# A change to a kernel

A Trainium2 kernel in raw Bass. Each change is traced through the code before it is run; then its result is given, and at the end why.

## The inputs

The reference program's inputs, by name, type and shape:

~~~text
x: float32 [32, 256, 128]
adj: float32 [32, 256, 256]
L0_gnn_w_se: float32 [3, 128]
L0_gnn_b_se: float32 [3]
L0_gnn_conv1_w: float32 [128, 128, 1]
L0_gnn_bn1_g: float32 [128]
L0_gnn_bn1_b: float32 [128]
L0_gnn_bn1_m: float32 [128]
L0_gnn_bn1_v: float32 [128]
L0_gnn_conv2_w: float32 [128, 128, 17]
L0_gnn_bn2_g: float32 [128]
L0_gnn_bn2_b: float32 [128]
L0_gnn_bn2_m: float32 [128]
L0_gnn_bn2_v: float32 [128]
L0_gnn_w_msg: float32 [128, 128]
L0_gnn_b_msg: float32 [128]
L0_gnn_w_ih: float32 [384, 256]
L0_gnn_b_ih: float32 [384]
L0_gnn_w_hh: float32 [384, 128]
L0_gnn_b_hh: float32 [384]
L0_ffn_gate_w: float32 [128, 16]
L0_ffn_gate_b: float32 [16]
L0_ffn_w1: float32 [16, 128, 256]
L0_ffn_w2: float32 [16, 128, 256]
L0_ffn_w3: float32 [16, 256, 128]
L1_gnn_W_t: float32 [128, 128]
L1_gnn_b_t: float32 [128]
L1_gnn_W_h: float32 [128, 128]
L1_gnn_theta: float32 [128, 128]
L1_ffn_gate_w: float32 [128, 8]
L1_ffn_gate_b: float32 [8]
L1_ffn_w1: float32 [8, 128, 512]
L1_ffn_b1: float32 [8, 512]
L1_ffn_w2: float32 [8, 512, 128]
L1_ffn_b2: float32 [8, 128]
L2_gnn_W_rel: float32 [128, 128]
L2_gnn_b_rel: float32 [128]
L2_gnn_W_root: float32 [128, 128]
L2_gnn_ln_gamma: float32 [128]
L2_gnn_ln_beta: float32 [128]
L2_ffn_W_fx: float32 [512, 128]
L2_ffn_b_fx: float32 [512]
L2_ffn_W_x: float32 [512, 128]
L2_ffn_b_x: float32 [512]
L2_ffn_W_slice: float32 [64, 64]
L2_ffn_b_slice: float32 [64]
L2_ffn_temperature: float32 [1, 8, 1, 1]
L2_ffn_hy_in_w: float32 [1168, 512]
L2_ffn_hy_conv_w: float32 [640, 3]
L2_ffn_hy_conv_b: float32 [640]
L2_ffn_hy_dt_bias: float32 [8]
L2_ffn_hy_A_log: float32 [8]
L2_ffn_hy_D: float32 [8]
L2_ffn_hy_fcD_w: float32 [8, 512]
L2_ffn_hy_norm_w: float32 [512]
L2_ffn_hy_out_w: float32 [512, 512]
L2_ffn_out_w: float32 [128, 512]
L2_ffn_out_b: float32 [128]
L3_gnn_Wq: float32 [128, 128]
L3_gnn_Wk: float32 [128, 128]
L3_gnn_Wv: float32 [128, 128]
L3_gnn_Wo: float32 [128, 128]
L3_gnn_bo: float32 [128]
L3_ffn_ln1_w: float32 [128]
L3_ffn_ln2_w: float32 [128]
L3_ffn_wq: float32 [128, 128]
L3_ffn_wk: float32 [64, 128]
L3_ffn_wv: float32 [64, 128]
L3_ffn_wo: float32 [128, 128]
L3_ffn_router_w: float32 [8, 128]
L3_ffn_w1: float32 [8, 341, 128]
L3_ffn_w2: float32 [8, 128, 341]
L3_ffn_w3: float32 [8, 341, 128]
~~~

## The kernel

This version passes the check below. Parts that the changes do not touch are left out, as marked.

~~~python
from contextlib import ExitStack
import numpy as np
import concourse.bass as bass
from concourse import mybir
F32 = mybir.dt.float32
F32R = mybir.dt.float32r
BF16 = mybir.dt.bfloat16
I32 = mybir.dt.int32
U32 = mybir.dt.uint32
ALU = mybir.AluOpType
ACT = mybir.ActivationFunctionType
AX = mybir.AxisListType
ds = bass.ds
P = 128
D = 128
# ... lines 16 to 22 left out
def every_turn(eng, body, count=TURNS, begin=1):
# ... lines 24 to 34 left out
class Layout:
    def __init__(self, **fields):
        self.at, self.cols = {}, 0
        for name, (rows, cols) in fields.items():
            self.at[name] = (self.cols, rows, cols)
            self.cols += cols
    def view(self, region, name):
        c, rows, cols = self.at[name]
        return region[0:rows, c:c + cols]
    def pack(self, arrays):
        out = np.zeros((P, self.cols), np.float32)
        for name, (c, rows, cols) in self.at.items():
            out[0:rows, c:c + cols] = np.reshape(arrays[name], (rows, cols))
        return out
LAYOUT = {}
# ... lines 50 to 55 left out
def begin_phase(nc, c, name, nxt):
    s = {k: c.sem(f"{name}_{k}") for k in ("merged", "var_eps", "rstd")}
    k = c.order.index(name)
    with nc.Block() as block:
        @block.sync
        def _(sp):
            if nxt:
                sp.dma_start(c.block[nxt], c.dram[nxt]).then_inc(c.w_ready[nxt], 16)
            sp.wait_ge(c.w_ready[name], 16)
# ... lines 65 to 72 left out
def rsqrt(v, c, sem):
    y, part = c.rstd, c.between
    then(v, v.tensor_scalar(part[:].bitcast(U32), c.var_eps[:].bitcast(U32), 1, None, ALU.logical_shift_right), sem, 1)
    then(v, v.tensor_scalar(y[:].bitcast(U32), part[:].bitcast(U32), -1.0, float(0x5F3759DF), ALU.mult, ALU.add), sem, 2)
    n = 2
    for _ in range(4):
        then(v, v.scalar_tensor_tensor(part[:], y[:], -0.5, y[:], ALU.mult, ALU.mult), sem, n + 1)
        then(v, v.tensor_tensor(part[:], part[:], c.var_eps[:], ALU.mult), sem, n + 2)
        then(v, v.scalar_tensor_tensor(y[:], part[:], 1.5, y[:], ALU.add, ALU.mult), sem, n + 3)
# ... lines 82 to 85 left out
        ins = v.tensor_scalar(h[:, k, :], c.src[:, t, :], c.rstd[:, ds(t, 1)], c.shift[:, ds(t, 1)],
                              ALU.mult, ALU.add)
# ... lines 88 to 92 left out
        ins = v.bn_stats(c.ST[:, ds(turn * TT + k, 1), :], c.xs[:, k, :])
# ... lines 94 to 107 left out
def wait_past(eng, sem, value):
    if not isinstance(value, int) or value > 0:
        eng.wait_ge(sem, value)
# ... lines 111 to 114 left out
def phase_gnn0(nc, c):
# ... lines 116 to 121 left out
    with ExitStack() as ctx:
        def sb(name, shape):
            return ctx.enter_context(nc.sbuf_tensor("g0_" + name, shape, F32))
        def sem(name):
            return c.sem("g0_" + name)
# ... lines 127 to 144 left out
        B = c.bank
# ... lines 146 to 162 left out
        with nc.Block() as block:
# ... lines 164 to 187 left out
            def _(v):
# ... lines 189 to 220 left out
                def turn(t, par, first, last):
                    second = isinstance(t, int) and t == 1
                    before = None if first else counted(v, t)
# ... lines 224 to 288 left out
            def _(a):
                def evac_hT(t, par):
                    a.wait_ge(hT_ps, t + 1)
                    a.activation(hT[par][:], B[0][:], ACT.Copy).then_inc(hT_ready, 1)
                a.wait_ge(consts, 2)
                evac_hT(0, 0)
                def turn(t, par, first, last):
# ... lines 296 to 309 left out
                    a.activation(sqT, B[4][0:3, :], ACT.Square, bias=w["b_se"]).then_inc(s_ready, 1)
# ... lines 311 to 320 left out
                    a.activation(nmp[:], B[3][:], ACT.Copy).then_inc(nmp_ready, 1)
                    a.wait_ge(xpre_ready, t + 1)
                    a.activation(xconv[:], q[:], ACT.Relu, bias=shift2).then_inc(xconv_ready, 1)
# ... lines 324 to 326 left out
                    a.activation(B[5][:], B[5][:], ACT.Tanh, bias=rz_half[:, 0:1], scale=0.5).then_inc(r_ready, 1)
                    a.wait_ge(z_ps, t + 1)
                    a.activation(B[6][:], B[6][:], ACT.Tanh, bias=rz_half[:, 1:2], scale=0.5).then_inc(z_ready, 1)
                    a.wait_ge(npre_ready, t + 1)
                    a.activation(B[7][:], e[:], ACT.Tanh, bias=w["b_ih"][:, 2:3]).then_inc(n_ready, 1)
# ... lines 332 to 336 left out
            def _(pe):
# ... lines 338 to 349 left out
                def turn(t, par, first, last):
# ... lines 351 to 408 left out
                    for gate, done in ((0, r_ps), (2, n_ps), (1, z_ps)):
                        mm(B[5 + gate][:], w_ih[:, 0, gate, :], xconv[:], start=False, stop=True).then_inc(done, 1)
                every_turn(pe, turn)
                to_tokens(TURNS - 1)
                route.tensor_rank(pe, TURNS - 2)
                route.tensor_hT(pe, TURNS - 1, 1)
                route.tensor_logits(pe, TURNS - 1)
                route.tensor_rank(pe, TURNS - 1)
class Experts:
    def __init__(self, count, hidden, top, gated, eps=0.0, capacity=None):
        self.count, self.hidden, self.top, self.gated = count, hidden, top, gated
        self.eps, self.capacity = eps, capacity
        self.chunks = -(-hidden // P)
        self.tiles = top * TILES + count
# ... lines 423 to 429 stand in the diff
    "ffn3": Experts(8, 341, 2, True, eps=1e-9),
}
FLT_MAX = 3.4028234e38
TOKENS = TILES * P
ROW = D + 4
REGION = 2 * TOKENS
NOWHERE = float(1 << 22)
def moe_fields(m):
# ... lines 438 to 444 stand in the diff
    w = {n: L.view(c.block[name], n) for n in L.at}
    r = c.moe
    moe_table(nc, c, name, m, w, r)
    moe_experts(nc, c, name, m, w, r)
    moe_combine(nc, c, name, m, w, r)
def moe_state(nc, c, name, m, r, ctx):
    def sb(n, shape, dt=F32):
        return ctx.enter_context(nc.sbuf_tensor(f"{name}_{n}", shape, dt))
    r.gate = [sb(f"gate{k}", [P, TILES]) for k in range(m.top)]
    r.used = sb("used", [P, m.count])
    r.ones, r.upto = sb("ones", [P, P]), sb("upto", [P, P])
    r.ones16, r.upto16 = sb("ones16", [P, P], BF16), sb("upto16", [P, P], BF16)
    r.experts, r.offsets = sb("experts", [1, m.tiles // 4], I32), sb("offsets", [1, m.tiles], I32)
    r.pad_at, r.pad = sb("pad_at", [1, m.count], I32), sb("pad", [P, ROW])
    r.tile_order = sb("tile_order", [P, m.tiles])
    r.padded = c.dma_sem[name, "padded", 0]
class Route:
    def __init__(self, nc, c, name, r, ctx, rows_bank, logits_bank, rank_bank, in_phase=True):
# ... lines 463 to 468 left out
        E = m.count
        def sb(n, shape, dt=F32):
            return ctx.enter_context(nc.sbuf_tensor(f"{name}_r_{n}", shape, dt))
        def sem(n):
            return c.sem(f"{name}_r_{n}")
# ... lines 474 to 503 left out
    def vector_begin(self, v):
        v.wait_ge(self.c.w_ready[self.name], 16)
        v.memset(self.r.used[:], 0.0)
        v.memset(self.r.pad[:], 0.0)
        for rows in self.h:
# ... lines 509 to 540 left out
    def vector_first(self, v, t, par, now):
        w = self.w
        v.wait_ge(self.logits_ps, now)
        if "gate_b" in w:
            v.tensor_tensor(self.left[:], self.of_tiles(self.logits_bank), self.experts_(w["gate_b"]), ALU.add).then_inc(self.logits_in, 1)
# ... lines 546 to 554 left out
        first = self.h[par][:, :, D + 1]
# ... lines 556 to 582 left out
    def vector_gates(self, v, t, now):
# ... lines 584 to 588 left out
        if m.top > 1:
# ... lines 590 to 598 left out
            v.tensor_tensor(r.gate[1][:, at], self.second[:], self.pair[:], ALU.mult).then_inc(self.routed, 1)
# ... lines 600 to 602 left out
    def vector_places(self, v, t, par, now):
# ... lines 604 to 611 left out
        if m.capacity:
# ... lines 613 to 618 left out
            v.tensor_tensor(r.gate[0][:, ds(t * TT, TT)], self.den[:], self.kept_f[:], ALU.mult).then_inc(self.routed, 1)
    def pool_begin(self, g):
        r = self.r
        g.memset(r.ones[:], 1.0)
        g.memset(r.upto[:], 1.0).then_inc(self.filled, 1)
        g.wait_ge(self.filled, 1)
        g.affine_select(out=r.upto[:], in_=r.upto[:], compare_op=ALU.is_ge, fill=0.0, base=0,
                        pattern=[[1, P]], channel_multiplier=-1).then_inc(self.filled, 1)
        g.wait_ge(self.filled, 2)
# ... lines 628 to 643 left out
        for par in range(2):
# ... lines 645 to 654 left out
    def scalar_hT(self, a, t):
        a.wait_ge(self.hT_ps, t + 1)
        wait_past(a, self.logits_ps, t)
        if "ln2" in self.w:
            a.activation(self.hT[:], self.rows_bank[:], ACT.Copy, scale=self.w["ln2"]).then_inc(self.hT_ready, 1)
        else:
            a.activation(self.hT[:], self.rows_bank[:], ACT.Copy).then_inc(self.hT_ready, 1)
# ... lines 662 to 681 left out
    def tensor_logits(self, pe, t):
        E = self.m.count
# ... lines 684 to 688 left out
    def tensor_rank(self, pe, t):
        E, r = self.m.count, self.r
# ... lines 691 to 700 left out
def moe_table(nc, c, name, m, w, r):
    E, B = m.count, c.bank
    with ExitStack() as ctx:
        def sb(n, shape, dt=F32):
            return ctx.enter_context(nc.sbuf_tensor(f"{name}_t_{n}", shape, dt))
        def sem(n):
            return c.sem(f"{name}_t_{n}")
        count, room = sb("count", [P, E]), sb("room", [P, E])
        count_i, whole_i = sb("count_i", [P, E], U32), sb("whole_i", [P, E], U32)
        ends = [sb(f"ends{i}", [P, E]) for i in range(2)]
        passed, part = (sb(n, [P, 2, E]) for n in ("passed", "part"))
        expert, number, first, limit, past, local = (sb(n, [P, 2]) for n in "expert number first limit past local".split())
        spread = sb("spread", [P, 4, P])
        packed = sb("packed", [1, m.tiles // 4])
        count_ps, spread_ready, row_ps, step, pads_ready = (sem(n) for n in "count_ps spread_ready row_ps step pads_ready".split())
# ... lines 716 to 719 left out
        with nc.Block() as block:
            @block.tensor
            def _(pe):
                pe.matmul(B[0][:, 0:E], r.ones[:], r.used[:], start=True, stop=True).then_inc(count_ps, 1)
# ... lines 724 to 728 left out
            def _(sp):
                sp.wait_ge(pads_ready, 1)
                for e in range(E):
                    at = sp.value_load(r.pad_at[0:1, e:e + 1], min_val=0, max_val=(E - 1) * REGION + TOKENS)
                    sp.dma_start(c.sorted_rows[ds(at, P), :], r.pad[:]).then_inc(r.padded, 16)
            @block.vector
            def _(v):
# ... lines 736 to 741 left out
                v.tensor_scalar(r.pad_at[:], B[0][0:1, 0:E], 1.0, None, ALU.add).then_inc(pads_ready, 1)
# ... lines 743 to 766 left out
                for k in range(4):
                    col = local if k < 2 else expert
                    ins = v.tensor_scalar(spread[:, k, :], c.ident[:], col[:, k % 2:k % 2 + 1], None, ALU.mult)
                ins.then_inc(spread_ready, 1)
                v.wait_ge(row_ps, 1)
                v.tensor_copy(r.offsets[:], B[1][0:1, 0:m.tiles])
                v.tensor_scalar(r.tile_order[:], B[1][:, 2 * P:2 * P + m.tiles], -1.0, float(E), ALU.mult, ALU.add)
                four = B[1][0:1, 2 * P:2 * P + m.tiles].rearrange("p (q k) -> p q k", k=4)
                done(v.tensor_copy(packed[:], four[:, :, 3]))
                for k in (2, 1, 0):
                    done(v.scalar_tensor_tensor(packed[:], packed[:], float(E), four[:, :, k], ALU.mult, ALU.add))
                v.tensor_copy(r.experts[:], packed[:])
def moe_experts(nc, c, name, m, w, r):
# ... lines 780 to 789 stand in the diff
        def sem(n):
            return c.sem(f"{name}_e_{n}")
        rows_in = [sb(f"rows_in{i}", [P, Q, ROW]) for i in range(2)]
        rows_out = [sb(f"rows_out{i}", [P, Q, D]) for i in range(2)]
# ... lines 794 to 815 stand in the diff
            @block.sync
            def _(sp):
                sp.wait_ge(r.padded, 16 * E)
                def load(q, par, first, last):
                    wait_past(sp, xT_ps, q - 1)
                    wait_past(sp, token_ready, q - 1)
                    for k in range(Q):
                        at = sp.value_load(r.offsets[0:1, ds(q * Q + k, 1)], min_val=0, max_val=(E - 1) * REGION + TOKENS)
                        sp.dma_start(rows_in[par][:, k, :], c.sorted_rows[ds(at, P), :]).then_inc(gathered[par], 16)
                every_turn(sp, load, QUADS)
            @block.gpsimd
# ... lines 827 to 833 stand in the diff
                                             rows_out[par][:, k, :], None).then_inc(scattered[par], 16)
                every_turn(g, scatter, QUADS)
                for par in range(2):
# ... lines 837 to 846 stand in the diff
                    now = counted(v, q + 1)
                    v.tensor_tensor(other[:], rows_in[par][:, :, D + 1], r.tile_order[:, at], ALU.not_equal).then_inc(other_ready, 1)
                    v.wait_ge(other_ready, now)
                    v.scalar_tensor_tensor(other[:], other[:], float(TOKENS), rows_in[par][:, :, D], ALU.mult, ALU.add).then_inc(token_ready, 1)
                    v.wait_ge(token_ready, now)
                    v.tensor_tensor(targets[:, at], other[:], w["spare"][:, at], ALU.min).then_inc(targets_set, 1)
                def results(q, par):
                    experts = [] if m.gated else quad_experts(v, q)
                    wait_past(v, scattered[par], 8 * Q * (q - par))
                    v.wait_ge(targets_set, q + 1)
                    v.tensor_scalar(scatter_at[par][:], targets[:, ds(q * Q, Q)], 0.0, None, ALU.add)
                    v.wait_ge(y_ps, (q + 1) * Q)
                    y = B[6 + par][:].rearrange("p (k d) -> p k d", k=Q)
                    if m.gated:
                        ins = v.tensor_copy(rows_out[par][:], y)
                    else:
                        b2 = w["b2"].rearrange("p (e d) -> p e d", e=E)
                        for k in range(Q):
# ... lines 865 to 886 stand in the diff
            def _(a):
                def evac_xT(q, par):
                    a.wait_ge(xT_ps, q + 1)
                    wait_past(a, h_ps, (q - 1) * Q)
                    if "ln2" in w:
# ... lines 892 to 918 stand in the diff
                    pe.wait_ge(gathered[par], 8 * Q * (q - par) + 16 * Q)
                    wait_past(pe, xT_ready, q)
# ... lines 921 to 955 stand in the diff
                def quad(q, par, first, last):
# ... lines 957 to 975 stand in the diff
        def sb(n, shape, dt=F32):
            return ctx.enter_context(nc.sbuf_tensor(f"{name}_c_{n}", shape, dt))
        def sem(n):
            return c.sem(f"{name}_c_{n}")
        y = [[sb(f"y{i}{k}", [P, TT, D]) for k in range(m.top)] for i in range(2)]
        loaded = [sem(f"loaded{i}") for i in range(2)]
        weighted, summed, used = sem("weighted"), sem("summed"), sem("used")
        if m.capacity:
            finite, instead, lowest = (sb(n, [P, TT, D]) for n in ("finite", "instead", "lowest"))
# ... lines 985 to 1037 left out
def phase_gnn1(nc, c):
# ... lines 1039 to 1041 left out
    B = c.bank
    with ExitStack() as ctx:
        def sb(n, shape, dt=F32):
            return ctx.enter_context(nc.sbuf_tensor(f"g1_{n}", shape, dt))
        def sem(n):
            return c.sem(f"g1_{n}")
# ... lines 1048 to 1050 left out
        one = sb("one", [P, 1])
# ... lines 1052 to 1067 left out
        with nc.Block() as block:
# ... lines 1069 to 1094 left out
            def _(v):
                v.memset(one[:], 1.0).then_inc(one_ready, 1)
# ... lines 1097 to 1115 left out
                def turn(t, par, first, last):
                    second = isinstance(t, int) and t == 1
                    if not first:
                        before = counted(v, t)
# ... lines 1120 to 1157 left out
            def _(a):
                def evac_hT(t, par):
                    a.wait_ge(hT_ps, t + 1)
                    a.activation(hT[par][:], B[0][:], ACT.Copy).then_inc(hT_ready, 1)
                def evac_het(t, par):
                    a.wait_ge(het_ps, t + 1)
                    a.activation(het[par][:], tiles4(B[3][:]), ACT.Copy).then_inc(het_ready, 1)
# ... lines 1165 to 1235 left out
def phase_gnn2(nc, c):
# ... lines 1237 to 1239 left out
    B = c.bank
    def wide(ap):
        return ap[:, None, :].broadcast_to([P, TT, D])
    with ExitStack() as ctx:
        def sb(n, shape, dt=F32):
            return ctx.enter_context(nc.sbuf_tensor(f"g2_{n}", shape, dt))
        def sem(n):
            return c.sem(f"g2_{n}")
        both = [sb(f"both{i}", [P, TT, D]) for i in range(2)]
# ... lines 1249 to 1258 left out
        with nc.Block() as block:
# ... lines 1260 to 1297 left out
            def _(a):
# ... lines 1299 to 1313 left out
                def turn(t, par, first, last):
                    a.wait_ge(hT_ps, t + 1)
                    a.activation(hT[par][:], B[4 * par][:], ACT.Copy).then_inc(hT_ready, 1)
# ... lines 1317 to 1319 left out
                    a.activation(aggT[par][:], B[4 * par + 1][:], ACT.Copy).then_inc(agg_ready, 1)
# ... lines 1321 to 1362 left out
def phase_ffn2(nc, c):
# ... lines 1364 to 1374 left out
    B = c.bank
# ... lines 1376 to 1381 left out
    with ExitStack() as ctx:
        def sb(n, shape, dt=F32):
            return ctx.enter_context(nc.sbuf_tensor(f"f2_{n}", shape, dt))
        def sem(n):
            return c.sem(f"f2_{n}")
# ... lines 1387 to 1425 left out
        with nc.Block() as block:
            @block.gpsimd
            def _(g):
                def turn(t, par, first, last):
                    rows_, now = ds(t * TT, TT), counted(g, t + 1)
                    g.wait_ge(c.w_ready["ffn2"], 16)
# ... lines 1432 to 1448 left out
            def _(v):
# ... lines 1450 to 1454 left out
                v.memset(ones[:], 1.0).then_inc(filled, 1)
# ... lines 1456 to 1458 left out
                v.wait_ge(filled, 1)
                then(v, v.tensor_scalar(ones[:], ones[:], last_row, None, ALU.mult), filled, 2)
                v.tensor_tensor(differ[:], c.ident[:], ones[:], ALU.subtract).then_inc(differ_ready, 1)
# ... lines 1462 to 1526 left out
                def turn(t, par, first, last):
# ... lines 1528 to 1564 left out
                    v.scalar_tensor_tensor(xT[:].rearrange("p k n -> p (k n)"), tx[:], 1.0, xc[:].rearrange("p k a s -> p (k a s)"),
                                           ALU.add, ALU.mult).then_inc(xT_ready, 1)
# ... lines 1567 to 1586 left out
                    v.wait_ge(y_ps, t + 1)
# ... lines 1588 to 1602 left out
            def _(a):
                a.activation(neg_a[:], w["a_log"], ACT.Exp).then_inc(a_exp, 1)
                def evac_hT(t):
                    a.wait_ge(hT_ps, t + 1)
                    a.activation(hT[:], B[0][:], ACT.Copy).then_inc(hT_ready, 1)
                def pooled_piece(t, g):
                    a.wait_ge(ph_ps, t * 2 + g + 1)
                    a.activation(pooled_h[:, g, :], B[4 + 2 * g][:], ACT.Copy).then_inc(ph_ready, 1)
# ... lines 1611 to 1616 left out
                def swT_piece(t, k):
                    a.wait_ge(swT_ps, t * TT + k + 1)
                    a.activation(swT[:, k], B[0][:].rearrange("p (j n) -> p j n", j=KC), ACT.Copy).then_inc(swT_ready, 1)
# ... lines 1620 to 1622 left out
                def tail_y(t):
                    a.wait_ge(yT_ps, t + 1)
                    a.activation(ygT[:].rearrange("p k n -> p (k n)"), B[1][:], ACT.Copy).then_inc(ygT_ready, 1)
# ... lines 1626 to 1632 left out
                def tail_p(t):
                    for g in range(2):
                        a.wait_ge(pm_ps, t * 2 + g + 1)
                        a.activation(pm[:, g].rearrange("p k d -> p (k d)"), B[1 - g][:], ACT.Copy).then_inc(pm_ready, 1)
                def turn(t, par, first, last):
# ... lines 1638 to 1653 left out
                    a.activation(xpad[:, :, :, TAPS2 - 1:], B[5][:].rearrange("p (k a s) -> p k a s", k=KC, a=2), ACT.Copy).then_inc(xpad_ready, 1)
                    a.wait_ge(bcd_ps, t + 1)
                    a.activation(bcpad[:, :, :, TAPS2 - 1:], B[6][0:NS2, 0:2 * P].rearrange("p (k a s) -> p k a s", k=2, a=2), ACT.Copy)
                    a.activation(dtr[:], B[6][:, 2 * P:2 * P + 2 * HEADS2], ACT.Copy).then_inc(bcd_ready, 1)
# ... lines 1658 to 1670 left out
                    a.activation(xtok[:], B[5][:], ACT.Copy).then_inc(xtok_ready, 1)
# ... lines 1672 to 1684 left out
            def _(pe):
# ... lines 1686 to 1756 left out
                def turn(t, par, first, last):
# ... lines 1758 to 1828 left out
                    ins.then_inc(y_ps, 1)
# ... lines 1830 to 1839 left out
def phase_gnn3(nc, c):
# ... lines 1841 to 1843 left out
    B = c.bank
    NH, VW, QUADS = 8, 32, 4
    MISC, T_BANK, PV, S = (B[0][:], (B[1][:], B[6][:]), B[7][:], [B[i][:] for i in range(2, 6)])
    with ExitStack() as ctx:
        def sb(n, shape, dt=F32):
            return ctx.enter_context(nc.sbuf_tensor(f"{name}_{n}", shape, dt))
        def sem(n):
            return c.sem(f"{name}_{n}")
# ... lines 1852 to 1871 left out
        with nc.Block() as block:
            @block.sync
            def _(sp):
                def load(t, par, first, last):
                    if not first:
                        wait_past(sp, pt_ready, (t - 1) * 4 * QUADS)
# ... lines 1878 to 1880 left out
            def _(g):
                def turn(t, par, first, last):
                    rows_, now = ds(t * TT, TT), counted(g, t + 1)
                    g.wait_ge(c.w_ready[name], 16)
# ... lines 1885 to 1889 left out
            def _(v):
                for one in vv:
                    v.memset(one[:, :, :, HD_G:], 0.0).then_inc(fill, 1)
                v.wait_ge(fill, 2)
                for one in vv:
                    v.memset(one[:, :, :, HD_G:HD_G + 1], 1.0).then_inc(fill, 1)
# ... lines 1896 to 1915 left out
                def norm_o(t, parity):
                    v.wait_ge(oT_ps, 2 * t + parity + 1)
                    part = MISC.rearrange("p (k i d) -> p k i d", k=TT, d=32)
                    v.reciprocal(rsum[:, parity, :, :], part[:, :, :, HD_G]).then_inc(rsum_ready, 1)
# ... lines 1920 to 1951 left out
            def _(a):
# ... lines 1953 to 1957 left out
                def evac_k(t, par):
                    a.wait_ge(k_ps, t + 1)
                    a.activation(kT[par][:], MISC, ACT.Copy).then_inc(k_ready, 1)
                def evac_v(t, par):
                    a.wait_ge(v_ps, t + 1)
                    a.activation(vv[par][:, :, :, 0:HD_G], MISC.rearrange("p (k i d) -> p k i d", k=TT, i=NH),
                                 ACT.Copy).then_inc(v_ready, 1)
                def exp(t, q):
                    n = t * QUADS + q
                    wait_past(a, pt_ps, 4 * (n - 1))
                    for j in range(4):
                        a.wait_ge(low_ready, 4 * n + j + 1)
                        for qt in range(2):
                            ins = a.activation(prob[q % 2][:, j, qt, :], S[j][:, qt * NODES:qt * NODES + NODES], ACT.Exp,
                                               bias=low[q % 2][:, j, qt:qt + 1], scale=-1.0)
                        ins.then_inc(exp_ready, 1)
                def evac_o(t, par, q):
# ... lines 1975 to 1979 left out
                    a.activation(oe[parity][:, g * NODES:(g + 1) * NODES], PV[:, 0:NODES], ACT.Copy).then_inc(oe_ready, 1)
                def evac_onT(t):
                    a.wait_ge(onT_ps, t + 1)
                    a.activation(onT[:], MISC, ACT.Copy).then_inc(onT_ready, 1)
# ... lines 1984 to 2020 left out
            def _(pe):
# ... lines 2022 to 2077 left out
                def outputs_T(t, parity, end=0):
                    pe.wait_ge(oe_ready, t * QUADS + 3 + parity)
# ... lines 2080 to 2140 left out
def phase_att3(nc, c):
# ... lines 2142 to 2144 left out
    NH, QUADS = 4, 2
# ... lines 2146 to 2151 left out
    with ExitStack() as ctx:
        def sb(n, shape, dt=F32):
            return ctx.enter_context(nc.sbuf_tensor(f"{name}_{n}", shape, dt))
        def sem(n):
            return c.sem(f"{name}_{n}")
# ... lines 2157 to 2181 left out
        with nc.Block() as block:
# ... lines 2183 to 2199 left out
            def _(v):
                var = c.MV[:, :, 1]
                v.wait_ge(c.w_ready[name], 16)
                v.tensor_copy(far16[:], w["far"])
                v.tensor_copy(ident16[:], c.ident[:]).then_inc(once, 1)
# ... lines 2205 to 2258 left out
                def turn(t, par, first, last):
                    two, three = counted(v, t - 1), counted(v, t - 2)
                    def T(q, j):
# ... lines 2262 to 2312 left out
            def _(a):
# ... lines 2314 to 2324 left out
                def evac_hT(t):
                    a.wait_ge(hT_ps, t + 1)
                    wait_past(a, v_ps, t)
                    a.activation(hT[:], M0, ACT.Copy, scale=w["ln1"]).then_inc(hT_ready, 1)
                def evac_v(t, par):
                    a.wait_ge(v_ps, t + 1)
                    a.activation(vv[par][:], M0.rearrange("p (k i d) -> p k i d", k=TT, i=NH), ACT.Copy).then_inc(v_ready, 1)
                def exp(t, par, q, j):
# ... lines 2333 to 2335 left out
                    for qt, (c0, keys) in enumerate(SPAN):
                        ins = a.activation(prob[q][:, j, c0:c0 + keys], S[j][:, c0:c0 + keys], ACT.Exp,
                                           bias=low[q][:, j, qt:qt + 1], scale=-1.0,
                                           accum_out=sums[par][:, 2 * q + qt, j:j + 1])
                    ins.then_inc(exp_ready, 1)
                def evac_T(t, par, q, j):
# ... lines 2342 to 2344 left out
                    a.activation(probT[q][:, j, :], T_BANK[:, 0:WIDTH], ACT.Copy).then_inc(pt_ready, 1)
                def evac_o(t, q):
                    a.wait_ge(pv_ps, t * QUADS + q + 1)
                    if q == 0:
                        wait_past(a, oT_ps, t)
                    a.activation(oe[:, q * NODES:(q + 1) * NODES], PV[:, 0:NODES], ACT.Copy).then_inc(oe_ready, 1)
                def evac_onT(t):
                    a.wait_ge(onT_ps, t + 1)
                    a.activation(onT[:], M0, ACT.Copy).then_inc(onT_ready, 1)
# ... lines 2354 to 2359 left out
                def turn(t, par, first, last):
                    def T(q, j):
# ... lines 2362 to 2405 left out
            def _(pe):
# ... lines 2407 to 2467 left out
                def outputs_T(t, end=False):
                    pe.wait_ge(oe_ready, (t + 1) * QUADS)
# ... lines 2470 to 2497 left out
                def turn(t, par, first, last):
                    def T(q, j):
# ... lines 2500 to 2554 left out
def program(nc, dram, order):
    with ExitStack() as ctx:
# ... lines 2557 to 2559 left out
        def sb(name, shape, dt=F32):
            return ctx.enter_context(nc.sbuf_tensor(name, shape, dt))
        c.sem = lambda name: ctx.enter_context(nc.semaphore(name))
# ... lines 2563 to 2567 left out
        c.ident = sb("ident", [P, P])
# ... lines 2569 to 2577 left out
        c.bank = [ctx.enter_context(nc.psum_tensor(f"bank{i}", [P, 512], F32)) for i in range(8)]
        c.dma_sem = {(name, n, i): c.sem(f"{name}_{n}{i}") for name in MOE for n in ("dispatched", "gathered", "scattered", "padded") for i in range(1 if n == "padded" else 2)}
        c.w_ready = {n: c.sem("w_ready_" + n) for n in order}
# ... lines 2581 to 2588 left out
        with nc.Block() as block:
            @block.sync
            def _(sp):
                sp.dma_start(c.block[order[0]], dram[order[0]]).then_inc(c.w_ready[order[0]], 16)
# ... lines 2593 to 2595 left out
            def _(g):
                g.memset(c.minus_half[:], -0.5)
                g.memset(c.tick[:], 0.0)
                g.memset(c.ident[:], 0.0).then_inc(zeroed, 1)
# ... lines 2600 to 2610 left out
        for k, name in enumerate(order):
# ... lines 2612 to 2618 left out
            with ExitStack() as phase:
                used = []
                def sem(n):
                    used.append(phase.enter_context(nc.semaphore(n)))
                    return used[-1]
# ... lines 2624 to 2626 left out
                with nc.Block() as block:
                    @block.gpsimd
                    def _(g):
                        for one in used:
                            g.sem_clear(one)
# ... lines 2632 to 2637 left out
def rows(a):
    return np.broadcast_to(np.reshape(a, (1, -1)), (P, np.size(a)))
def moe_numbers(m):
    lane = np.arange(P)[:, None]
    return dict(order=rows(m.count - np.arange(m.count)), base=rows(np.arange(m.count) * REGION - 1),
                tile_row=P * (lane + P * np.arange(2)), token=lane + P * np.arange(TILES),
                spare=2 * TOKENS + lane + P * np.arange(m.tiles))
def layout_arrays(inp):
# ... lines 2646 to 2648 left out
        return {k[len(prefix):]: v for k, v in g.items() if k.startswith(prefix)}
    a = of("L0_gnn_")
    out["gnn0"] = dict(
        conv1=a["conv1_w"][:, :, 0].T, conv2=a["conv2_w"].transpose(1, 2, 0), w_se=a["w_se"].T, b_se=a["b_se"],
        bn=np.stack([a[f"bn{l}_{k}"] for l in (1, 2) for k in "gbmv"], 1), w_msg=a["w_msg"].T, b_msg=rows(a["b_msg"]),
        w_ih=a["w_ih"].reshape(3, D, 2, D).transpose(3, 2, 0, 1), w_hh=a["w_hh"].reshape(3, D, D).transpose(2, 0, 1),
        b_ih=a["b_ih"].reshape(3, D).T, b_hh=a["b_hh"].reshape(3, D).T)
    for name, prefix in (("ffn0", "L0_ffn_"), ("ffn1", "L1_ffn_")):
        a, m = of(prefix), MOE[name]
        first = np.concatenate([a["w1"], a["w2"]], 2) if m.gated else a["w1"]
# ... lines 2659 to 2665 stand in the diff
    out["gnn2"] = dict(w_rel=a["W_rel"], w_root=a["W_root"], b_rel=rows(a["b_rel"]), gamma=rows(a["ln_gamma"]), beta=rows(a["ln_beta"]))
    a = of("L2_ffn_")
    diagonal = np.zeros((P, P), np.float32)
    for k in range(2):
        diagonal[k * SL:(k + 1) * SL, k * SL:(k + 1) * SL] = a["W_slice"].T
    def chunks(m):
        return m.reshape(KC, P, -1).transpose(1, 0, 2)
    i = np.arange(P)
    same = i[:, None] // SL == i[None, :] // SL
    conv, cb = a["hy_conv_w"], a["hy_conv_b"]
    out["ffn2"] = dict(
        w_fx=a["W_fx"].T, b_fx=rows(a["b_fx"]), w_x=chunks(a["W_x"]), b_x=a["b_x"].reshape(KC, P).T, w_slice=diagonal,
# ... lines 2678 to 2690 left out
    d = np.arange(P) % HD_A
    turned = np.arange(P) // HD_A * HD_A + (d + HD_A // 2) % HD_A
    kv = np.arange(P) // HD_A // 2 * HD_A + d
    angle = np.outer(1.0 / 10000.0 ** (np.arange(0, HD_A, 2, dtype=np.float32) / HD_A),
                     np.arange(NODES, dtype=np.float32))[d % (HD_A // 2)]
    q, k_ = np.arange(P)[:, None], np.arange(NODES)[None, :]
    far = (k_[:, :P] > q) * np.float32(1e30)
    out["att3"] = dict(
        ln1=a["ln1_w"], wq=a["wq"].T, wq_rot=a["wq"].T[:, turned], wk=a["wk"].T[:, kv], wk_rot=a["wk"].T[:, kv[turned]],
        wv=a["wv"].T[:, kv], cos=np.cos(angle), sin=np.sin(angle) * np.where(d < HD_A // 2, -1, 1)[:, None],
        far=far, wo=a["wo"].T)
# ... lines 2702 to 2709 stand in the diff
def kernel(**inputs):
    import concourse.bacc as _bacc
    from concourse.bass_utils import run_bass_kernel_spmd as _run
    adj = np.asarray(inputs["adj"])
    arrays = {"x": np.ascontiguousarray(np.asarray(inputs["x"]).reshape(-1, D)),
              "adj": np.ascontiguousarray(adj.reshape(-1, NODES)),
              "adjT": np.ascontiguousarray(adj.transpose(0, 2, 1).reshape(-1, NODES))}
    arrays.update(layout_arrays(inputs))
    nc = _bacc.Bacc("TRN2", target_bir_lowering=False, num_devices=1)
    dram = {n: nc.dram_tensor("in_" + n, a.shape, F32, kind="ExternalInput").ap() for n, a in arrays.items()}
# ... lines 2720 to 2723 left out
~~~

## The check

Each version is built for the chip and then run in the instruction-level simulator with its race detector on. The run must end, and the outputs must be finite and agree with the reference within bounds. A version can fail by a data race, a semaphore race, a deadlock, NaN or inf, wrong values, a read of memory that it has not written, or a refusal by the build. The simulator fills memory that was never written with NaN and refuses most reads of bytes that still belong to an earlier tile.

## Change 1, to the kernel above

~~~diff
--- before.py
+++ after.py
@@ -423,7 +423,8 @@
         assert self.tiles % 8 == 0
         self.bits = count.bit_length() - 1
         assert 1 << self.bits == count
-        self.width = 2 * hidden if gated else hidden
+        self.padded = self.chunks * P
+        self.width = 2 * self.padded if gated else self.padded
 MOE = {
     "ffn0": Experts(16, 256, 2, True),
     "ffn1": Experts(8, 512, 1, False, capacity=int(np.ceil(1.25 * TILES * P / 8))),
@@ -438,7 +439,7 @@
     return {"gate_w": (P, m.count), "w1": (P, m.count * m.width), "w3": (P, m.count * m.chunks * D),
             "order": (P, m.count), "base": (P, m.count), "tile_row": (P, 2), "token": (P, TILES), "spare": (P, m.tiles)}
 LAYOUT["ffn0"] = Layout(gate_b=(P, 16), **moe_fields(MOE["ffn0"]))
-LAYOUT["ffn1"] = Layout(gate_b=(P, 8), b1=(P, 8 * 512), b2=(P, 8 * D), **moe_fields(MOE["ffn1"]))
+LAYOUT["ffn1"] = Layout(gate_b=(P, 8), b1=(P, 8 * 4), b2=(P, 8 * D), **moe_fields(MOE["ffn1"]))
 LAYOUT["ffn3"] = Layout(ln2=(P, 1), **moe_fields(MOE["ffn3"]))
 def phase_moe(nc, c, name):
     m, L = MOE[name], LAYOUT[name]
@@ -780,10 +781,13 @@
     E, NCH, B = m.count, m.chunks, c.bank
     Q = 4
     QUADS = m.tiles // Q
+    HALF = m.padded
     split = m.width > 512
     w1 = w["w1"].rearrange("p (e h) -> p e h", e=E)
     w3 = w["w3"].rearrange("p (e c d) -> p e c d", e=E, c=NCH)
-    LAG_T, LAG_Y = 1, 2
+    LAG = AHEAD = 2
+    PART = m.width // 2
+    ON_ACT = NCH // 2
     with ExitStack() as ctx:
         def sb(n, shape, dt=F32):
             return ctx.enter_context(nc.sbuf_tensor(f"{name}_e_{n}", shape, dt))
@@ -794,22 +798,26 @@
         scatter_at = [sb(f"scatter_at{i}", [P, Q], U32) for i in range(2)]
         targets, other = sb("targets", [P, m.tiles]), sb("other", [P, Q])
         xT = [sb(f"xT{i}", [P, Q * P]) for i in range(2)]
-        act = [sb(f"act{i}", [P, m.hidden]) for i in range(2)] if m.gated else None
-        hid = [sb(f"hid{i}", [P, NCH * P]) for i in range(Q)]
-        hidT = [sb(f"hidT{i}", [P, NCH * P]) for i in range(2)]
-        (filled, other_ready, token_ready, targets_set, xT_ps, xT_ready, h_ps, act_ready, hid_ready, hidT_ps, hidT_ready, y_ps,
-         y_ready) = (sem(n) for n in (
-             "filled other_ready token_ready targets_set xT_ps xT_ready h_ps act_ready hid_ready hidT_ps hidT_ready y_ps "
-             "y_ready").split())
+        act = [sb(f"act{i}", [P, HALF]) for i in range(2)] if m.gated else None
+        hid = [sb(f"hid{i}", [P, HALF]) for i in range(Q)]
+        mine = [sb(f"mine{i}", [P, m.width]) for i in range(Q)]
+        (mine_act, mine_vec, other_ready, token_ready, targets_set, xT_ps, xT_ready, h_ps, act_ready, hid_ready, y_ps, y_ready) = (sem(n) for n in (
+            "mine_act mine_vec other_ready token_ready targets_set xT_ps xT_ready h_ps act_ready hid_ready y_ps y_ready").split())
         gathered, scattered = ([c.dma_sem[name, n, i] for i in range(2)] for n in ("gathered", "scattered"))
         def first_banks(k):
             if split:
                 i = 1 + 2 * (k % 2)
-                return B[i][:, 0:m.hidden], B[i + 1][:, 0:m.hidden]
-            return B[1 + k][:, 0:m.hidden], B[1 + k][:, m.hidden:m.width]
+                return B[i][:, 0:HALF], B[i + 1][:, 0:HALF]
+            return B[1 + k][:, 0:HALF], B[1 + k][:, HALF:m.width]
+        def chunk(ap, ch):
+            return ap[:, ch * P:(ch + 1) * P]
+        def bias(e, ch):
+            return w["b1"].rearrange("p (e c) -> p e c", e=E)[:, ds(e, 1), ch]
         def quad_experts(eng, q):
             four = eng.value_load(r.experts[0:1, ds(q, 1)], min_val=0, max_val=E ** Q - 1)
             return [(four >> (m.bits * k)) & (E - 1) for k in range(Q)]
+        def ahead(k, now, after):
+            return mine[(k + AHEAD) % Q], now[k + AHEAD] if k + AHEAD < Q else after[k + AHEAD - Q]
         def unit_before(q, par, k, lag):
             return (q, par, k - lag) if k >= lag else (q - 1, 1 - par, k - lag + Q)
         with nc.Block() as block:
@@ -827,7 +835,7 @@
             def _(g):
                 def scatter(q, par, first, last):
                     done = counted(g, q + 1)
-                    g.wait_ge(filled, 1)
+                    g.wait_ge(c.w_ready[name], 16)
                     g.wait_ge(y_ready, done)
                     for k in range(Q):
                         g.indirect_dma_start(c.y_rows, bass.IndirectOffsetOnAxis(scatter_at[par][:, k:k + 1], 0),
@@ -837,10 +845,6 @@
                     g.wait_ge(scattered[par], 16 * Q * (QUADS // 2))
             @block.vector
             def _(v):
-                for one in hid:
-                    ins = v.memset(one[:], 0.0)
-                ins.then_inc(filled, 1)
-                v.wait_ge(filled, 1)
                 def set_targets(q, par):
                     v.wait_ge(gathered[par], 8 * Q * (q - par) + 16 * Q)
                     at = ds(q * Q, Q)
@@ -865,22 +869,30 @@
                             ins = v.tensor_tensor(rows_out[par][:, k:k + 1, :], y[:, k:k + 1, :], b2[:, ds(experts[k], 1), :], ALU.add)
                     ins.then_inc(y_ready, 1)
                 def quad(q, par, first, last):
-                    experts = [] if m.gated else quad_experts(v, q)
+                    experts = quad_experts(v, q)
+                    after = None if last else quad_experts(v, q + 1)
                     for k in range(Q):
                         u = q * Q + k
                         gate, up = first_banks(k)
-                        wait_past(v, hidT_ps, u - Q + 1)
+                        if not (last and k + AHEAD >= Q):
+                            wait_past(v, h_ps, u + AHEAD - Q + 1)
+                            place, e = ahead(k, experts, after)
+                            v.tensor_scalar(place[:, None, PART:], w1[:, ds(e, 1), PART:], 1.0, None, ALU.mult).then_inc(mine_vec, 1)
+                        wait_past(v, y_ps, u - Q + 1)
                         if m.gated:
                             v.wait_ge(act_ready, u + 1)
-                            v.tensor_tensor(hid[k][:, 0:m.hidden], act[k % 2][:], up, ALU.mult).then_inc(hid_ready, 1)
+                            v.tensor_tensor(hid[k][:], act[k % 2][:], up, ALU.mult).then_inc(hid_ready, 1)
                         else:
-                            b1 = w["b1"].rearrange("p (e h) -> p e h", e=E)[:, ds(experts[k], 1), :]
                             v.wait_ge(h_ps, u + 1)
-                            v.tensor_tensor(hid[k][:, None, :], gate[:, None, :], b1, ALU.add).then_inc(hid_ready, 1)
+                            for ch in range(ON_ACT, NCH):
+                                ins = v.tensor_scalar(chunk(hid[k][:], ch), chunk(gate, ch), bias(experts[k], ch), 0.0, ALU.add, ALU.max)
+                            ins.then_inc(hid_ready, 1)
                         if k == 0:
                             set_targets(q, par)
                         if k == 3 and not first:
                             results(q - 1, 1 - par)
+                for k, e in zip(range(AHEAD), quad_experts(v, 0)):
+                    v.tensor_scalar(mine[k][:, None, PART:], w1[:, ds(e, 1), PART:], 1.0, None, ALU.mult).then_inc(mine_vec, 1)
                 every_turn(v, quad, QUADS)
                 results(QUADS - 1, 1)
             @block.scalar
@@ -892,27 +904,31 @@
                         a.activation(xT[par][:], B[0][:], ACT.Copy, scale=w["ln2"]).then_inc(xT_ready, 1)
                     else:
                         a.activation(xT[par][:], B[0][:], ACT.Copy).then_inc(xT_ready, 1)
+                for k, e in zip(range(AHEAD), quad_experts(a, 0)):
+                    a.activation(mine[k][:, None, 0:PART], w1[:, ds(e, 1), 0:PART], ACT.Copy).then_inc(mine_act, 1)
                 evac_xT(0, 0)
-                def evac_hidT(q, par, k):
-                    u = q * Q + k
-                    a.wait_ge(hidT_ps, u + 1)
-                    wait_past(a, y_ps, u - 1)
-                    a.activation(hidT[k % 2][:], B[5][:, 0:NCH * P], ACT.Copy if m.gated else ACT.Relu).then_inc(hidT_ready, 1)
                 def quad(q, par, first, last):
+                    experts = quad_experts(a, q)
+                    after = None if last else quad_experts(a, q + 1)
                     for k in range(Q):
                         u = q * Q + k
                         gate, up = first_banks(k)
+                        if not (last and k + AHEAD >= Q):
+                            wait_past(a, h_ps, u + AHEAD - Q + 1)
+                            place, e = ahead(k, experts, after)
+                            a.activation(place[:, None, 0:PART], w1[:, ds(e, 1), 0:PART], ACT.Copy).then_inc(mine_act, 1)
+                        a.wait_ge(h_ps, u + 1)
                         if m.gated:
-                            a.wait_ge(h_ps, u + 1)
                             wait_past(a, hid_ready, u - 1)
                             a.activation(act[k % 2][:], gate, ACT.Silu).then_inc(act_ready, 1)
-                        if not (first and k < LAG_T):
-                            evac_hidT(*unit_before(q, par, k, LAG_T))
+                        else:
+                            wait_past(a, y_ps, u - Q + 1)
+                            for ch in range(ON_ACT):
+                                ins = a.activation(chunk(hid[k][:], ch), chunk(gate, ch), ACT.Relu, bias=bias(experts[k], ch))
+                            ins.then_inc(act_ready, 1)
                         if k == 1 and not last:
                             evac_xT(q + 1, 1 - par)
                 every_turn(a, quad, QUADS)
-                for k in range(LAG_T):
-                    evac_hidT(*unit_before(QUADS, 0, k, LAG_T))
             @block.tensor
             def _(pe):
                 def to_features(q, par):
@@ -921,35 +937,31 @@
                     for k in range(Q):
                         ins = pe.transpose(B[0][:, k * P:(k + 1) * P], rows_in[par][:, k, 0:D], c.ident[:])
                     ins.then_inc(xT_ps, 1)
-                def first_product(q, par, k, e):
+                def first_product(q, par, k):
                     u = q * Q + k
                     if k == 0:
                         pe.wait_ge(xT_ready, q + 1)
                     wait_past(pe, hid_ready, u - (2 if split else Q) + 1)
-                    gate, up = first_banks(k)
+                    if not m.gated:
+                        wait_past(pe, act_ready, u - Q + 1)
                     x = xT[par][:, k * P:(k + 1) * P]
-                    weights = w1[:, ds(e, 1), :].rearrange("p e h -> p (e h)")
-                    if split:
-                        pe.matmul(gate, x, weights[:, 0:m.hidden], start=True, stop=True)
-                        ins = pe.matmul(up, x, weights[:, m.hidden:m.width], start=True, stop=True)
-                    else:
-                        ins = pe.matmul(B[1 + k][:, 0:m.width], x, weights, start=True, stop=True)
+                    weights = mine[k][:]
+                    pe.wait_ge(mine_act, u + 1)
+                    pe.wait_ge(mine_vec, u + 1)
+                    for i, part in enumerate(first_banks(k) if m.gated else first_banks(k)[0:1]):
+                        for ch in range(NCH):
+                            ins = pe.matmul(chunk(part, ch), chunk(weights[:, i * HALF:(i + 1) * HALF], ch), x, start=True, stop=True)
                     ins.then_inc(h_ps, 1)
-                def transpose_hidden(q, par, k):
+                def second_product(q, par, k, e):
                     u = q * Q + k
                     pe.wait_ge(hid_ready, u + 1)
-                    wait_past(pe, hidT_ready, u)
-                    for ch in range(NCH):
-                        ins = pe.transpose(B[5][:, ch * P:(ch + 1) * P], hid[k][:, ch * P:(ch + 1) * P], c.ident[:])
-                    ins.then_inc(hidT_ps, 1)
-                def second_product(q, par, k, e):
-                    u = q * Q + k
-                    pe.wait_ge(hidT_ready, u + 1)
+                    if not m.gated:
+                        pe.wait_ge(act_ready, u + 1)
                     if k == 0:
                         wait_past(pe, y_ready, q - 1)
                     for ch in range(NCH):
                         weights = w3[:, ds(e, 1), ch, :].rearrange("p e d -> p (e d)")
-                        ins = pe.matmul(B[6 + par][:, k * D:(k + 1) * D], hidT[k % 2][:, ch * P:(ch + 1) * P], weights,
+                        ins = pe.matmul(B[6 + par][:, k * D:(k + 1) * D], chunk(hid[k][:], ch), weights,
                                         start=(ch == 0), stop=(ch == NCH - 1))
                     ins.then_inc(y_ps, 1)
                 to_features(0, 0)
@@ -957,19 +969,15 @@
                     now = quad_experts(pe, q)
                     before = now if first else quad_experts(pe, q - 1)
                     for k in range(Q):
-                        first_product(q, par, k, now[k])
+                        first_product(q, par, k)
                         if k == 0 and not last:
                             to_features(q + 1, 1 - par)
-                        if not (first and k < LAG_T):
-                            transpose_hidden(*unit_before(q, par, k, LAG_T))
-                        if not (first and k < LAG_Y):
-                            second_product(*unit_before(q, par, k, LAG_Y), now[k - LAG_Y] if k >= LAG_Y else before[k - LAG_Y])
+                        if not (first and k < LAG):
+                            second_product(*unit_before(q, par, k, LAG), now[k - LAG] if k >= LAG else before[k - LAG])
                 every_turn(pe, quad, QUADS)
                 before = quad_experts(pe, QUADS - 1)
-                for k in range(LAG_Y):
-                    if k < LAG_T:
-                        transpose_hidden(*unit_before(QUADS, 0, k, LAG_T))
-                    second_product(*unit_before(QUADS, 0, k, LAG_Y), before[k - LAG_Y])
+                for k in range(LAG):
+                    second_product(*unit_before(QUADS, 0, k, LAG), before[k - LAG])
 def moe_combine(nc, c, name, m, w, r):
     ends = name == c.order[-1]
     with ExitStack() as ctx:
@@ -2659,7 +2667,7 @@
         second = a["w3"] if m.gated else a["w2"]
         out[name] = dict(gate_w=a["gate_w"], gate_b=rows(a["gate_b"]), w1=first.transpose(1, 0, 2),
                          w3=second.reshape(m.count, m.chunks, P, D).transpose(2, 0, 1, 3), **moe_numbers(m))
-    out["ffn1"].update(b1=rows(a["b1"]), b2=rows(a["b2"]))
+    out["ffn1"].update(b1=a["b1"].reshape(m.count, m.chunks, P).transpose(2, 0, 1), b2=rows(a["b2"]))
     a = of("L1_gnn_")
     out["gnn1"] = dict(theta=a["theta"], w_t=a["W_t"], w_h=a["W_h"], b_t=rows(a["b_t"]))
     a = of("L2_gnn_")
@@ -2702,8 +2710,10 @@
     m = MOE["ffn3"]
     second = np.zeros((m.count, 3 * P, D), np.float32)
     second[:, 0:m.hidden] = a["w2"].transpose(0, 2, 1)
-    first = np.concatenate([a["w1"], a["w3"]], 1)
-    out["ffn3"] = dict(ln2=a["ln2_w"], gate_w=a["router_w"].T, w1=first.transpose(2, 0, 1),
+    first = np.zeros((D, m.count, 2, m.padded), np.float32)
+    for k, part in enumerate((a["w1"], a["w3"])):
+        first[:, :, k, 0:m.hidden] = part.transpose(2, 0, 1)
+    out["ffn3"] = dict(ln2=a["ln2_w"], gate_w=a["router_w"].T, w1=first,
                        w3=second.reshape(m.count, m.chunks, P, D).transpose(2, 0, 1, 3), **moe_numbers(m))
     return {n: LAYOUT[n].pack(out[n]) for n in out}
 ORDER = ["gnn0", "ffn0", "gnn1", "ffn1", "gnn2", "ffn2", "gnn3", "att3", "ffn3"]
~~~

### Trace

1. The diff, hunk by hunk.
 - `Experts`: new `padded = chunks * P`; `width` comes from it. ffn0: 256/512. ffn1: 512/512. ffn3: 384/768 (was 341/682).
 - `LAYOUT["ffn1"]`: `b1` shrinks from 8*512 to 8*4 columns.
 - `moe_experts` constants: `HALF`, `LAG = AHEAD = 2`, `PART`, `ON_ACT`.
 - Buffers: `act` and `hid` become `[P, HALF]`; `mine` (4 x `[P, width]`) is new; `hidT` goes. Semaphores `mine_act`, `mine_vec` in; `filled`, `hidT_ps`, `hidT_ready` out. New helpers are `chunk`, `bias`, `ahead`.
 - gpsimd: the wait on `filled` becomes `w_ready[name]`.
 - vector: memsets of `hid` go; copies into `mine[PART:]`; new `hid` writes.
 - scalar: copies into `mine[0:PART]`; `evac_hidT` goes; for ffn1, Relu of chunks 0 and 1.
 - tensor: the first product is turned (weights stationary, tokens moving), banks 1 to 4; the transposes into bank 5 go; the second product reads `hid`.
 - host: `b1` per chunk, ffn3's `w1` padded.

2. Shapes of the turned product. `matmul(chunk(part, ch), chunk(weights...), x)` has a 128x128 lhsT with input features on partitions, and a 128x128 rhs of features by tokens. The output is hidden by tokens. The second product uses `chunk(hid[k][:], ch)` as lhsT, hidden on partitions, against `w3[:, e, ch, :]`. The result is tokens by D. The removed transpose is no longer needed.

3. Do several `start=True` matmuls in one bank destroy each other? The Trainium skill on PSUM says that the first-matmul flag clears written bits, not data. Each chunk is one complete matmul over its own columns, so chunks 0 to 3 keep their values.

4. Host layouts. ffn3's `first` is (D, 8, 2, 384), flattened as expert, part, hidden, which matches `i * HALF` inside width 768. Columns 341 to 383 are zero; Silu(0)*0 gives 0, and the matching `second` rows are zero. `b1` becomes (128, 8, 4), and `bias(e, ch)` picks a `[P, 1]` column. For ffn0, 512 columns hold both parts of 256. Values close.

5. Are all bytes of `hid` written without the memset? Gated: `v.tensor_tensor(hid[k][:], act[k % 2][:], up, ALU.mult)` writes all `HALF`. ffn1: scalar writes chunks 0 and 1, vector chunks 2 and 3, all 512 columns. PE writes every bank column they read, 384 in ffn3. Closed.

6. `mine` production. Units 0 and 1 are copied before the loop, so both counts are 2. At u=0 the copy serves unit 2 in slot 2; `wait_past(..., u - 1)` is skipped. At u=2 it fills slot 0 for unit 4 after `h_ps >= 1`, when unit 0 is finished. At middle u=9 it fills slot 3 for unit 11 after `h_ps >= 8`, so unit 7 is finished. In the last quad k=2 and k=3 make no copy; the total is exactly 4*QUADS. PE waits `mine_act` and `mine_vec >= u + 1`. At k=2 and 3 the index is `after[k - 2]`, the next quad's first two experts. Closed.

7. Does ACT or vector read `w1` before it is loaded? `vector_begin` waits `w_ready[self.name]` for routing, and `moe_table` has its own Block before the experts Block. The prior routing, which needs `gate_w` of the same load, also feeds `r.used`. `r.experts` is written by vector at the end of `moe_table`, and the register loads are in the later phase. Closed as far as printed.

8. `hid` reuse. At u=4, vector (and ACT in ffn1) waits `y_ps >= 1`; unit 0's second product is finished. At u=9, `y_ps >= 6`, so unit 5 in the same slot is finished. The second product waits `hid_ready >= u + 1`, and for ffn1 also `act_ready >= u + 1`. Both writers are covered.

9. `act` reuse: `wait_past(a, hid_ready, u - 1)` covers unit u-2 in the same of two buffers. PSUM reuse: split waits `hid_ready >= u - 1`; the unsplit form waits `u - 3`. For ffn1 the added `act_ready >= u - 3` covers the scalar reader. PE overwrites no bank that is still being read.

10. Deadlock trial. PE at u does the first product u, then the second product u-2. The latter needs `hid_ready >= u - 1`, which depends on `h_ps >= u - 1`, already issued. Vector at unit (q,3) runs `results(q - 1)`, needing `y_ps >= 4q`; PE issues the last of these at (q,1). PE's unit (q,1) needs `mine` copied at (q-1,3) and a hidden result of (q-1,3), or older. PE's k=0 wait of `y_ready >= q - 1` is met by vector at (q-1,3). The scalar evacuation of q+1 at k=1 needs PE's k=0 transpose. After the loop `LAG` issues the last two units. No cycle.

11. Does dropping `filled` expose scatter? `g.wait_ge(y_ready, done)` remains, and `scatter_at` is written by vector earlier than the incrementing instruction. The Trainium skill makes VectorE a strict FIFO. Closed.

12. Now the readers of each first bank. In the gated form without split, ACT reads `gate` in bank 1+k and increments `act_ready`; vector waits `act_ready >= u + 1` before reading `up` in that bank. They are serial. ffn3 has separate banks and the same wait.

13. ffn1, with `m.gated` false and `split` false: `gate` is `B[1 + k][:, 0:512]`, one whole bank on 128 partitions. Vector has `v.wait_ge(h_ps, u + 1)` and then reads chunks 2 and 3, columns 256 to 511. ACT has `a.wait_ge(h_ps, u + 1)` and reads chunks 0 and 1, columns 0 to 255. Is there any wait between the two? Vector's other waits are `h_ps >= u - 1` and `y_ps >= u - 3`. ACT's are the same two. Vector waits on nothing that ACT signals for this unit, and ACT does not wait `hid_ready` in this branch. At u=0 both are released by `h_ps = 1`; at u=9 by `h_ps = 10`. Bank 1+k is open to both engines at once, in all four quadrants.

14. Does reading disjoint columns rescue it? The Trainium skill on PSUM says no: ScalarE reading with VectorE reading one bank and quadrant raises a collision, also at disjoint columns, and readers can get wrong data. It asks for a guard by bank and quadrant, not by address. Before the change only vector read this bank, before `evac_hidT` used bank 5. So this pair is new. Whether the simulator's conflict check counts two reads is not shown by the printed code; byte-level race rules would not.

15. Remaining places. Space: in ffn3 `mine` adds 4*768*4 = 12288 bytes and `hidT` returned 3072; ffn1's block loses 16256 bytes. The total cannot be formed. Operands: fp32 SBUF to SBUF copies, PSUM reads by vector and scalar, and a `[P, 1]` bias are legal for both. Registers on vector and scalar grow by one more quad load; the printed lines do not show a limit.

16. Weighing. Data flow, counts and values close. The one unguarded pair is ffn1's ACT Relu and vector add-max on the same bank `B[1 + k]` with only `h_ps` before both. The forecast is a PSUM bank conflict, met at the first quad of ffn1. The main doubt is whether the check treats two reads as a conflict; otherwise the version passes, with `mine` reuse as its riskiest access, closed by `wait_past(..., h_ps, u + AHEAD - Q + 1)`.

Verdict before the run: it fails with a data race (chance of passing: 48 in 100).

### Result

The version failed with a data race.

~~~text
PsumBankConflict: PSUM bank conflict (core 0): DVE READ(bank1) and the earlier Activation READ(bank1) both use PSUM bank 1, partitions 0-31, and nothing orders them: the earlier instruction is Activation instruction #873 and engine DVE is only synchronized with Activation instructions through #871.
Prior Instruction I-10031 : ACT Activation out=[dt.float32@ffn1_e_hid0_set:[[512, 128], [1, 128]]] in=[dt.float32@bank1_set:[[512, 128], [1, 128]], dt.float32@constants_set:R[Activation_tmp_10029][[16292, 128], [4, 1]], 1, 0] func=ActivationFunctionType.Relu 
Current Instruction I-8619 : DVE TensorScalarPtr out=[dt.float32@ffn1_e_hid0_set+256:[[512, 128], [1, 128]]] in=[dt.float32@bank1_set+256:[[512, 128], [1, 128]], dt.float32@constants_set:R[DVE_tmp_8628][[16292, 128], [4, 1]], 0] op0=AluOpType.add reverse0=False op1=AluOpType.max reverse1=False apply_transpose=False is_tensor_scalar_addr=False is_scalar_tensor_tensor=False is_tensor_tensor_scan=False negate_second_output=False 
Prior Instruction Traceback:
  File
~~~

## Trying a fix

Step 13 found this, with step 14 on the hardware rule: the message's DVE TensorScalarPtr on `bank1` column 256 and Activation #873 on column 0 are ffn1's two readers, DVE being synchronized only through #871. Vector needs `act_ready >= u + 1` first, as the gated branch has.

~~~diff
--- before.py
+++ after.py
@@ -885,4 +885,5 @@
                         else:
                             v.wait_ge(h_ps, u + 1)
+                            v.wait_ge(act_ready, u + 1)
                             for ch in range(ON_ACT, NCH):
                                 ins = v.tensor_scalar(chunk(hid[k][:], ch), chunk(gate, ch), bias(experts[k], ch), 0.0, ALU.add, ALU.max)
~~~

Scalar increments `act_ready` on its last Relu of the unit, so vector reads the bank afterwards. Scalar's next read of that bank follows a PE write that waited for `hid_ready`. Scalar's work for unit u needs nothing that vector does in unit u, so no cycle appears. The new risk is small; a second fault later in ffn1 or in ffn3, hidden until now, weighs more. Chance of passing: 88 in 100.

The patched version passed the check.

The run confirms that with `v.wait_ge(act_ready, u + 1)` the check finds no conflict and no deadlock; the patched version was not run on a chip. The patch cures the fault: ScalarE's last `Relu` of a unit now comes before VectorE's first read of that bank. It gives up the overlap of the two halves within one unit. The second fault that the forecast allowed for did not appear.

## Why change 1 failed

The rule that decides is the one cited in step 14: two engines may not use one PSUM bank and quadrant at once, reads against reads and disjoint columns included. Before the change, VectorE alone read the first product's bank in `ffn1`, and ScalarE's `Relu` read bank 5.

By that page's measurements a chip is harmed too when the reads overlap: `PSUM_COLLISION`, status 1004, and often wrong data. This kernel on a chip: not run.

The trace in hindsight. The forecast was right. Step 13 decided it by finding only `h_ps` before both readers; step 14 supplied the rule. The message settles step 14's doubt: two reads on disjoint columns count as a conflict.

Step 15 has a false count, "grow by one more quad load". Scalar's printed `quad` had no `quad_experts` call; it now has `experts` and, except in the last quad, `after`, with one more call before the loop. Vector in the gated phases also went from none to these; in `ffn1` its `quad` went from one to two, except in the last quad, plus the call before the loop.

Step 7 rests partly on left-out lines ("as far as printed"), and step 15 could form neither the space total nor the register limit. The patched version was built and passed, so none of the three made this check fail.

To carry over. When a change splits the reading of one PSUM bank between ScalarE and VectorE, check for a wait between the two engines per bank and quadrant, even for disjoint columns; a shared wait on the producer does not order them.
